# A change to a kernel

A Trainium2 kernel in raw Bass. Each change is traced through the code before it is run; then its result is given, and at the end why.

## The inputs

From the reference program:

~~~python
kernel_name = 'mk_vit_tower_d4_tok_img1024_r4_225faa'
~~~

The reference program's inputs, by name, type and shape:

~~~text
x: float32 [32, 3, 96, 96]
L0_tok_weight: float32 [256, 768]
L0_tok_class_token: float32 [1, 1, 256]
L0_tok_pos_embedding: float32 [1, 1, 256]
L0_attn_Wq: float32 [256, 256]
L0_attn_Wk: float32 [256, 256]
L0_attn_Wv: float32 [256, 256]
L0_attn_u: float32 [16, 16]
L0_attn_v: float32 [16, 16]
L0_attn_Wo: float32 [256, 256]
L0_attn_bo: float32 [256]
L0_ffn_w1: float32 [1024, 256]
L0_ffn_conv_w: float32 [1024, 1, 3]
L0_ffn_conv_b: float32 [1024]
L0_ffn_w2: float32 [256, 1024]
L1_attn_W1: float32 [256, 256]
L1_attn_b1: float32 [256]
L1_attn_W2: float32 [16, 256]
L1_attn_b2: float32 [16]
L1_attn_W3: float32 [16, 256]
L1_attn_b3: float32 [16]
L1_attn_A: float32 [256, 16]
L1_ffn_W1: float32 [4, 256, 1024]
L1_ffn_b1: float32 [4, 1024]
L1_ffn_W2: float32 [4, 1024, 256]
L1_ffn_b2: float32 [4, 256]
L1_ffn_Wu: float32 [256, 1]
L1_ffn_bu: float32 [1]
L2_attn_W_in: float32 [256, 1024]
L2_attn_conv_w: float32 [4, 1, 512]
L2_attn_conv_b: float32 [512]
L2_attn_W_x: float32 [512, 96]
L2_attn_W_dt: float32 [64, 512]
L2_attn_b_dt: float32 [512]
L2_attn_A_log: float32 [512, 16]
L2_attn_D: float32 [512]
L2_attn_W_out: float32 [512, 256]
L2_ffn_router_w: float32 [256, 16]
L2_ffn_gate_w: float32 [16, 256, 256]
L2_ffn_up_w: float32 [16, 256, 256]
L2_ffn_down_w: float32 [16, 256, 256]
L3_attn_w_ln1: float32 [256]
L3_attn_w_ln2: float32 [256]
L3_attn_W_qkvz: float32 [256, 3072]
L3_attn_W_ba: float32 [256, 16]
L3_attn_conv_w: float32 [2048, 4]
L3_attn_dt_bias: float32 [8]
L3_attn_A_log: float32 [8]
L3_attn_gate_norm_w: float32 [128]
L3_attn_W_out: float32 [1024, 256]
L3_attn_W_router: float32 [256, 8]
L3_attn_W_gate_e: float32 [8, 256, 128]
L3_attn_W_up_e: float32 [8, 256, 128]
L3_attn_W_down_e: float32 [8, 128, 256]
L3_ffn_w_ln1: float32 [256]
L3_ffn_Wq: float32 [256, 1024]
L3_ffn_Wkva: float32 [256, 64]
L3_ffn_Wkvb: float32 [32, 512]
L3_ffn_Wo: float32 [1024, 256]
L3_ffn_w_ln2: float32 [256]
L3_ffn_Wgate: float32 [256, 8]
L3_ffn_expert_bias: float32 [8]
L3_ffn_Wg: float32 [8, 256, 128]
L3_ffn_Wu: float32 [8, 256, 128]
L3_ffn_Wd: float32 [8, 128, 256]
L3_ffn_sWg: float32 [1, 256, 128]
L3_ffn_sWu: float32 [1, 256, 128]
L3_ffn_sWd: float32 [1, 128, 256]
~~~

## The kernel

This version passes the check below. Parts that the changes do not touch are left out, as marked.

~~~python
import math
from contextlib import ExitStack
import concourse.bass as bass
import numpy as np
from concourse import mybir
ALU = mybir.AluOpType
ACT = mybir.ActivationFunctionType
F32 = mybir.dt.float32
F32R = mybir.dt.float32r
BF16 = mybir.dt.bfloat16
U32 = mybir.dt.uint32
X = mybir.AxisListType.X
P = 128
B, S, D = 32, 37, 256
G = 3
TT = G * S
NT = 11
T = NT * TT
KC = D // P
NCH = 3
CH = T // NCH
BANK = 512
# ... lines 23 to 38 left out
def bufs(nc, stack):
    def sb(name, shape, dt=F32):
        return stack.enter_context(nc.sbuf_tensor(name, shape, dt))
    def ps(name, shape, dt=F32):
        return stack.enter_context(nc.psum_tensor(name, shape, dt))
    return sb, ps
def chain(eng, sem, at=0):
    n = [0]
    def link(ins):
        n[0] += 1
        ins.then_inc(sem, 1)
        eng.wait_ge(sem, at + n[0] + 1)
    link.count = lambda: n[0]
    return link
# ... lines 53 to 56 left out
def norm_transpose(nc, name, h, xT, ident, eps, center, w_dram=None, w_plus=0.0, x_tok=None, turn=True,
                   loads=(), ahead=(), arms=()):
    with ExitStack() as stack:
        sb, ps = bufs(nc, stack)
# ... lines 61 to 64 left out
        xn = x_tok if x_tok is not None else sb(f"{name}_xn", [TT, NT, D])
# ... lines 66 to 68 left out
        half = sb(f"{name}_half", [TT, NT])
# ... lines 70 to 76 left out
        block = stack.enter_context(nc.Block())
        @block.sync
        def _(sp):
            if w_dram is not None:
                sp.dma_start(w[:, :], w_dram).then_inc(s["w_loaded"], 16)
            for dst, src in loads:
                sp.dma_start(dst, src).then_inc(s["loaded"], 16)
            for dst, src, landed in ahead:
                sp.dma_start(dst, src).then_inc(landed, 16)
            if loads:
                sp.wait_ge(s["loaded"], 16 * len(loads) + 1)
# ... lines 88 to 129 left out
        def _(pool):
            for made in arms:
                arm(nc, made)
            for n, (a, b) in enumerate(halves):
                pool.wait_ge(s["var_ready"], n + 2)
                nc.gpsimd.tensor_tensor(rstd[:, a:b], var[:, a:b], half[:, a:b], ALU.pow).then_inc(s["rstd_ready"], 1)
# ... lines 136 to 172 left out
        sb, ps = bufs(nc, stack)
# ... lines 174 to 186 left out
        add = sb("tok_addend", [TT, NT, D])
        pos = sb("tok_pos", [TT, D])
# ... lines 189 to 191 left out
        half = sb("tok_halfb", [TT, NT])
# ... lines 193 to 201 left out
        block = stack.enter_context(nc.Block())
        @block.sync
        def _(sp):
            sp.dma_start(w[:, :, :], d["tok_w"]).then_inc(s["tok_w_in"], 16)
            for g, (a, b) in enumerate(parts):
                for lo, hi in ROWS:
                    sp.dma_start(x[lo:hi, a:b, :], d["patches"][lo:hi, a:b, :]).then_inc(s[f"tok_x{g}"], 16)
            for lo, hi in ROWS:
                sp.dma_start(add[lo:hi, :, :], d["tok_addend"][lo:hi]).then_inc(s["tok_add_in"], 16)
                sp.dma_start(pos[lo:hi, :], d["tok_pos"][lo:hi]).then_inc(s["tok_add_in"], 16)
# ... lines 212 to 235 left out
        def _(pool):
            pool.wait_ge(s["tok_half"], 2)
            for g, (a, b) in enumerate(parts):
                pool.wait_ge(s["tok_ms"], g + 2)
                nc.gpsimd.tensor_tensor(r[:, a:b], ms[:, a:b], half[:, a:b], ALU.pow).then_inc(s["tok_r"], 1)
                if g == 0:
                    pool.wait_ge(s["tok_add_in"], 65)
                for t in range(a, b):
                    nc.gpsimd.tensor_tensor(h[:, t, :], add[:, t, :], pos[:, :], ALU.add).then_inc(s["tok_base"], 1)
# ... lines 245 to 333 left out
def stage_attn0(nc, d, h, xT, ident):
# ... lines 335 to 337 left out
    W = QG * S
    PG = (H + G - 1) // G
    with ExitStack() as stack:
        sb, ps = bufs(nc, stack)
# ... lines 342 to 378 left out
        block = stack.enter_context(nc.Block())
# ... lines 380 to 617 left out
    pos = np.tile(np.arange(S), G)[None, :]
# ... lines 619 to 630 left out
def stage_ffn0(nc, d, h, xT, ident):
    F = 1024
    FC = F // P
    SP = S + 2
    with ExitStack() as stack:
        sb, ps = bufs(nc, stack)
# ... lines 637 to 661 left out
        acc = [sb(f"f_acc{u}", [P, B + 1, S]) for u in range(2)]
# ... lines 663 to 672 left out
        block = stack.enter_context(nc.Block())
# ... lines 674 to 755 left out
        def _(pool):
            for u in range(2):
                nc.gpsimd.memset(hp[u][:, :, :], 0.0).then_inc(s["f_edge"], 1)
            for g, (a, b) in enumerate(groups):
                pool.wait_ge(s["f_bc2"], g + 2)
                nc.gpsimd.tensor_tensor(act1[:, 0:MP, a * TT:b * TT], act1[:, 0:MP, a * TT:b * TT],
                                        bc[:, a * TT:b * TT].unsqueeze(1).broadcast_to([P, MP, (b - a) * TT]), ALU.mult
                                        ).then_inc(s["f_scaled"], 1)
# ... lines 764 to 870 left out
GROUPS = [(0, 4), (4, 8), (8, NT)]
def linear(sb, name, w_dram, n, bias_dram):
    w = sb(f"{name}_w", [P, KC, n])
    bias = sb(f"{name}_bias", [TT, n])
    return (w, bias, n), [(w[:, :, :], w_dram), (bias[:, :], bias_dram)]
def gate1(nc, d, h, xT, ident, ahead):
    N = 16
    W = D + 2 * N
    with ExitStack() as stack:
        sb, ps = bufs(nc, stack)
# ... lines 881 to 887 left out
        small = norm_small(sb, "g")
        (w, bias, _), loads = linear(sb, "gp", d["g_w"], W, d["g_bias"])
# ... lines 890 to 893 left out
        block = stack.enter_context(nc.Block())
# ... lines 895 to 900 left out
        def _(sp):
            for dst, src in loads:
                sp.dma_start(dst, src).then_inc(s["w_in"], 16)
            for dst, src, landed in ahead:
                sp.dma_start(dst, src).then_inc(landed, 16)
        @block.gpsimd
        def _(pool):
            norm_pool(nc, pool, s, small)
            for g, (a, b) in enumerate(GROUPS[:-1]):
                for t in range(a, b):
                    pool.wait_ge(s["out"], t + 1)
                    nc.gpsimd.tensor_tensor(h[:, t, :], h[:, t, :], ln[:, t, :], ALU.add)
# ... lines 913 to 941 left out
        def _(dve):
# ... lines 943 to 948 left out
            def biased(g):
                a, b = GROUPS[g]
                for t in range(a, b):
                    dve.wait_ge(s["mm"], t + 1)
                    nc.vector.tensor_tensor(pre[:, t, :], room(t), bias[:, :], ALU.add).then_inc(s["pre"], 1)
                dve.wait_ge(s["pre"], b)
                link(nc.vector.tensor_tensor(bc[:, a:b, :], pre[:, a:b, D:D + N], pre[:, a:b, D + N:W], ALU.mult))
                link(nc.vector.tensor_reduce(sm[:, a:b], bc[:, a:b, :], X, ALU.add))
# ... lines 957 to 978 left out
def fresh(nc, stack, names):
    made = {n: nc.alloc_semaphore(n) for n in names.split()}
    nc.all_engine_barrier()
    stack.callback(lambda: nc.clear_and_free_semaphores(list(made.values())))
    return made
HALVES = [(0, 6), (6, NT)]
ACT_TILES = (2, 5, 9)
def norm_dve(nc, dve, s, link, h, xn, small, eps, center, w=None, w_plus=0.0):
    stats, mv, var, half, rstd, shift = small
# ... lines 988 to 1020 left out
def norm_pool(nc, pool, s, small):
    stats, mv, var, half, rstd, shift = small
    for n, (a, b) in enumerate(HALVES):
        pool.wait_ge(s["var"], n + 1)
        nc.gpsimd.tensor_tensor(rstd[:, a:b], var[:, a:b], half[:, a:b], ALU.pow).then_inc(s["rstd"], 1)
def norm_act(nc, act, s, h, xn, small, center):
    stats, mv, var, half, rstd, shift = small
    for t in ACT_TILES:
        n = sum(t >= b for _, b in HALVES)
        if center:
            act.wait_ge(s["shift"], n + 1)
            ins = nc.scalar.activation(xn[:, t, :], h[:, t, :], ACT.Identity, scale=rstd[:, t:t + 1],
                                       bias=shift[:, t:t + 1])
# ... lines 1034 to 1037 left out
def norm_turn(nc, pe, s, xn, ident, at):
# ... lines 1039 to 1050 left out
def norm_small(sb, name):
    return [sb(f"{name}_{n}", shape) for n, shape in (
        ("stats", [TT, NT, 6]), ("mv", [TT, NT, 2]), ("varb", [TT, NT]), ("halfb", [TT, NT]), ("rstdb", [TT, NT]),
        ("shiftb", [TT, NT]))]
NORM_SEMS = "v w_loaded w_ready var rstd shift x_dve x_act turned xt_dve xt_act"
def normed_experts(nc, name, h, acc, xT, ident, eps, center, w_norm, w_plus, w_dram, E, U, FC, gated, layer, extra,
                   loads, up_bias=None, w0=None, w0_in=None):
    I = FC * P
    NU = 2 if gated else 1
    UPW = NU * KC * I
    BW = UPW + FC * D
    biases = up_bias is not None
    WC = BW + (D if biases else 0)
    UP = 3 * FC
    NS = 3
    LAG = 1 if FC > 2 else 2
    RB = min(2, (U + 1) // 2)
    L = E // U - 1
    LEAD = min(2, max(1, U // 2))
    units = [(u, g) for u in range(U) for g in range(3)]
    rw, rbias, RN = layer
    S0 = E - RN if gated else 0
    with ExitStack() as stack:
        sb, ps = bufs(nc, stack)
# ... lines 1075 to 1081 left out
        xn = sb(f"{name}_xn", [TT, NT, D])
        small = norm_small(sb, name)
        wn = sb(f"{name}_wn", [P, KC]) if w_norm is not None else None
        xh, xl = (sb(f"{name}_x{i}b", [P, KC, T + 1], F32R) for i in "hl")
        fetched = w0 is not None
        if not fetched:
            w0, w0_in = sb(f"{name}_wb0", [P, WC]), n["w0_in"]
        w = [w0] + [sb(f"{name}_wb{r}", [P, WC]) for r in range(1, RB)]
        wh = [sb(f"{name}_whb{u}", [P, WC], F32R) for u in range(U)]
        wl = [sb(f"{name}_wlb{u}", [P, WC], F32R) for u in range(U)]
        HW = (LAG + 1) * 4 * TT if LAG == 1 else T
        hh = sb(f"{name}_hh", [P, FC, HW], F32R)
        hl = sb(f"{name}_hl", [P, FC, HW], F32R)
        sg = sb(f"{name}_sg", [P, NS, 4 * TT])
        logits = sb(f"{name}_logits", [TT, NT, RN])
        gates = sb(f"{name}_gatesb", [TT, NT, E])
# ... lines 1098 to 1107 left out
        if biases:
            b1 = sb(f"{name}_b1", [P, E * FC])
            ones = sb(f"{name}_onesb", [1, TT])
            ones_r = sb(f"{name}_onesr", [1, TT], F32R)
        pu = ps(f"{name}_pu", [P, 2, NU, BANK])
        po = ps(f"{name}_po", [P, 4, BANK])
        pz = None if gated else ps(f"{name}_pz", [P, KC, BANK])
        block = stack.enter_context(nc.Block())
        def turned(g, k):
            if g < 2:
                return po[:, KC * g + k, :]
            return pu[:, 1, k, :] if gated else pz[:, k, :]
# ... lines 1120 to 1128 left out
        def slot(t, u, g):
            bank, half = divmod(t - GROUPS[g][0], 2)
# ... lines 1131 to 1154 left out
        def _(pool):
# ... lines 1156 to 1158 left out
            def low(i, u):
                r, q = raw(i, u)
                pool.wait_ge(s[f"wh{r}"], q + 2)
                nc.gpsimd.tensor_tensor(wl[u][:, :], w[r][:, :], wh[u][:, :].bitcast(F32), ALU.subtract
                                        ).then_inc(s[f"split{r}"], 1)
# ... lines 1164 to 1175 left out
        def _(pe):
# ... lines 1177 to 1188 left out
            def up(i, u, g, first=False):
                lo, hi = GROUPS[g]
                N = (hi - lo) * TT
# ... lines 1192 to 1200 left out
                for f in range(FC):
                    m = g * FC + f
                    pe.wait_ge(s["prod"], e * UP + m + 1)
                    for x in range(NU):
                        dst = pu[:, (m + u * UP) % 2, x, 0:N]
                        for k in range(KC):
                            at = (x * KC + k) * I + f * P
                            w_hi, w_lo = wh[u][:, at:at + P], wl[u][:, at:at + P]
                            x_hi, x_lo = xh[:, k, lo * TT:lo * TT + N], xl[:, k, lo * TT:lo * TT + N]
# ... lines 1210 to 1213 left out
            def down(i, u, g, first=False):
# ... lines 1215 to 1219 left out
                for t in range(lo, hi):
# ... lines 1221 to 1227 left out
                    for f in range(FC):
                        at = UPW + f * D
                        w_hi, w_lo = wh[u][:, at:at + D], wl[u][:, at:at + D]
                        o_h = hid_at(u, g) + (t - lo) * TT
                        h_hi, h_lo = (x[:, f, o_h:o_h + TT] for x in (hh, hl))
# ... lines 1233 to 1236 left out
            def turn(i, fresh_x=False):
# ... lines 1238 to 1259 left out
        def _(act):
# ... lines 1261 to 1268 left out
            def main(i, u, m):
                g, f = divmod(m, FC)
                lo, hi = GROUPS[g]
                N = (hi - lo) * TT
# ... lines 1273 to 1278 left out
                else:
                    nc.scalar.activation(sg[:, m % NS, 0:N], src, ACT.Relu, bias=b1[:, span(e * FC + f, 1)]
                                         ).then_inc(s["prod"], 1)
            def high(i, u, m):
                g, f = divmod(m, FC)
                lo, hi = GROUPS[g]
                e = i * U + u
                act.wait_ge(s["prod"], e * UP + m + 3)
                at = hid_at(u, g)
                nc.scalar.activation(hh[:, f, at:at + (hi - lo) * TT], sg[:, m % NS, 0:(hi - lo) * TT], ACT.Copy
                                     ).then_inc(s["high"], 1)
# ... lines 1290 to 1297 left out
            act.wait_ge(w0_in, 16)
            nc.scalar.activation(wh[0][:, 0:UPW], w0[:, 0:UPW], ACT.Copy).then_inc(n["w_hi"], 1)
            if wn is not None:
                act.wait_ge(n["w_ready"], 1)
            for g, (a, b) in enumerate(GROUPS):
                act.wait_ge(n["turned"], KC * (g + 1))
                nc.scalar.activation(xT[:, 1, a * TT:b * TT], turned(g, 1)[:, 0:(b - a) * TT], ACT.Copy,
                                     scale=wn[:, 1:2] if wn is not None else 1.0).then_inc(n["xt_act"], 1)
                end = b * TT + (b == NT)
                act.wait_ge(n["xt_act"], g + 1)
                nc.scalar.activation(xh[:, 1, a * TT:end], xT[:, 1, a * TT:end], ACT.Copy).then_inc(n["xh"], 1)
                act.wait_ge(n["xt_dve"], g + 1)
                nc.scalar.activation(xh[:, 0, a * TT:end], xT[:, 0, a * TT:end], ACT.Copy).then_inc(n["xh"], 1)
                if g == 0:
                    nc.scalar.activation(wh[0][:, UPW:], w0[:, UPW:], ACT.Copy).then_inc(s["wh0"], 1)
# ... lines 1313 to 1316 left out
            def odds():
# ... lines 1318 to 1320 left out
                else:
                    nc.scalar.activation(p[:, :, :], logits[:, :, :], ACT.Sigmoid).then_inc(n["exp"], 1)
# ... lines 1323 to 1334 left out
        def _(dve):
# ... lines 1336 to 1339 left out
            def turn_copy(g):
                a, b = GROUPS[g]
                dve.wait_ge(n["turned"], KC * g + 1)
                nc.vector.tensor_scalar(xT[:, 0, a * TT:b * TT], turned(g, 0)[:, 0:(b - a) * TT],
                                        wn[:, 0:1] if wn is not None else 1.0, None, ALU.mult
                                        ).then_inc(n["xt_dve"], 1)
            def x_low(g):
                a, b = GROUPS[g]
                end = b * TT + (b == NT)
                for k in (1, 0):
                    dve.wait_ge(n["xh"], KC * g + (2 if k == 0 else 1))
                    nc.vector.tensor_tensor(xl[:, k, a * TT:end], xT[:, k, a * TT:end],
                                            xh[:, k, a * TT:end].bitcast(F32), ALU.subtract).then_inc(n["xl"], 1)
            dve.wait_ge(n["armed"], 1)
            nc.vector.nop().then_inc(s["prod"], 1)
            nc.vector.nop().then_inc(s["low"], 2)
            nc.vector.nop().then_inc(s["acc"], 10)
# ... lines 1357 to 1366 left out
            wide = [TT, NT, RN]
            def scores():
                dve.wait_ge(n["logit_mm"], 1)
                nc.vector.tensor_tensor(logits[:, :, :],
                                        po[0:TT, 0, 0:NT * RN].rearrange("p (t e) -> p t e", e=RN),
                                        rbias[:, :].unsqueeze(1).broadcast_to(wide), ALU.add).then_inc(n["logit"], 1)
                dve.wait_ge(n["logit"], 1)
                if gated:
                    link(nc.vector.tensor_reduce(mx[:, :], logits[:, :, :], X, ALU.max))
                    nc.vector.tensor_tensor(p[:, :, :], logits[:, :, :], mx[:, :].unsqueeze(2).broadcast_to(wide),
                                            ALU.subtract).then_inc(n["logit"], 1)
            def picks():
# ... lines 1379 to 1381 left out
                link(nc.vector.tensor_tensor(p[:, :, :], p[:, :, :], mx[:, :].unsqueeze(2).broadcast_to(wide),
# ... lines 1383 to 1390 left out
            def top2():
                dve.wait_ge(n["idx"], 1)
                link(nc.vector.tensor_copy(pick[:, :, :], idx[:, :, 0:2]))
                for k in range(2):
                    last = nc.vector.tensor_tensor(hot[:, :, k, :], pick[:, :, k:k + 1].broadcast_to(wide),
                                                   extra[:, :].unsqueeze(1).broadcast_to(wide), ALU.is_equal)
# ... lines 1397 to 1401 left out
                for k in range(2):
                    last = nc.vector.tensor_tensor(hot[:, :, k, :], hot[:, :, k, :],
                                                   pick[:, :, k:k + 1].broadcast_to(wide), ALU.mult)
                link(last)
                nc.vector.tensor_tensor(gates[:, :, S0:], hot[:, :, 0, :], hot[:, :, 1, :], ALU.add
                                        ).then_inc(n["gates"], 1)
            def turns():
                dve.wait_ge(n["exp"], 1)
                for r in range(E):
                    if r == 0:
                        link(nc.vector.tensor_copy(gw[:, :, :], p[:, :, :]))
                    else:
                        link(nc.vector.tensor_scalar(gw[:, :, :], p[:, :, :], float(E), float(r), ALU.mult, ALU.is_gt))
                        link(nc.vector.tensor_tensor(gw[:, :, :], gw[:, :, :], p[:, :, :], ALU.mult))
                        link(nc.vector.tensor_scalar(gw[:, :, :], gw[:, :, :], 1.0 / (r + 1), None, ALU.mult))
                    dst = gates if r == 0 else gt
                    last = nc.vector.tensor_tensor(dst[:, :, :], gw[:, :, :].broadcast_to([TT, NT, E]),
                                                   extra[:, r:r + 1, :].broadcast_to([TT, NT, E]), ALU.mult)
                    if r:
                        link(last)
                        last = nc.vector.tensor_tensor(gates[:, :, :], gates[:, :, :], gt[:, :, :], ALU.add)
                    if r < E - 1:
                        link(last)
                last.then_inc(n["gates"], 1)
            def add(i, u, g):
                lo, hi = GROUPS[g]
                e = i * U + u
                dve.wait_ge(s["acc"], e * NT + hi)
                for t in range(lo, hi):
                    if (t - lo) % 2 == 0:
                        dve.wait_ge(s["down_mm"], e * NT + min(t + 2, hi) + 1)
                    nc.vector.scalar_tensor_tensor(acc[:, t, :], slot(t, u, g), flat2(gates[:, t:t + 1, span(e, 1)]),
                                                   acc[:, t, :], ALU.mult, ALU.add).then_inc(s["acc"], 1)
                if L and g == 2:
                    nc.vector.nop().then_inc(s[f"used{u}"], 1)
            def unit(i, u, g, before):
                lo, hi = GROUPS[g]
                N = (hi - lo) * TT
                for f in range(FC):
                    m = g * FC + f
                    c = (i * U + u) * UP + m
                    if gated:
                        dve.wait_ge(s["act"], c + 2)
                        nc.vector.tensor_tensor(sg[:, m % NS, 0:N], sg[:, m % NS, 0:N],
                                                pu[:, (m + u * UP) % 2, 1, 0:N], ALU.mult).then_inc(s["prod"], 1)
                    if f == 0 and before is not None and LAG == 2:
                        add(*before)
                    dve.wait_ge(s["high"], c + 2)
                    at = slice(hid_at(u, g), hid_at(u, g) + N)
                    nc.vector.tensor_tensor(hl[:, f, at], sg[:, m % NS, 0:N], hh[:, f, at].bitcast(F32), ALU.subtract
                                            ).then_inc(s["low"], 1)
                if before is not None and LAG == 1:
                    add(*before)
            def turn(i):
                for j, (u, g) in enumerate(units):
                    nxt = ahead(units, i, j, LAG)
                    if i == 0 and S0 and j < 2:
                        (picks, top2)[j]()
                    if i == 0 and S0 and j == 3:
                        dve.wait_ge(n["gates"], 1)
                    if nxt is not None:
                        unit(*nxt, before=(i, u, g))
                    else:
                        add(i, u, g)
            if gated:
                unit(0, 0, 0, None)
                scores()
                unit(0, 0, 1, None)
                if not S0:
                    picks()
                    top2()
                    dve.wait_ge(n["gates"], 1)
            else:
                scores()
                turns()
                unit(0, 0, 0, None)
                dve.wait_ge(n["gates"], 1)
            if acc is not h:
                dve.wait_ge(n["base"], NT)
            turn(0)
            if L > 1:
                with dve.Fori(1, L) as i:
# ... lines 1484 to 1512 stand in the diff
def stage_scan(nc, d, h, xT, ident):
    DI, R, N, K = 512, 64, 16, 4
    C = DI // P
    SP = S + K - 1
    NB = (B + 1) // NCH
    W = C * CH
    with ExitStack() as stack:
        sb, ps = bufs(nc, stack)
        xc = sb("s_xc", [P, NCH, C, CH])
        res = sb("s_res", [P, NCH, C, CH])
        delta = sb("s_delta", [P, NCH, C, CH])
        a = sb("s_a", [P, N, C])
        dd = sb("s_d", [P, C])
        bc_dram = nc.dram_tensor("s_bc", (NCH, N, 2, CH), F32, kind="Internal").ap()
        with ExitStack() as inner:
            sb2, ps2 = bufs(nc, inner)
            w_in = sb2("s_w_in", [P, KC, 2 * DI])
            w_x = sb2("s_w_x", [P, C, R + 2 * N])
            w_dt = sb2("s_w_dt", [R, DI])
            xdbl = sb2("s_xdbl", [R + 2 * N, T])
            cw = sb2("s_cw", [P, C, K])
            cb = sb2("s_cb", [P, C])
            b_dt = sb2("s_b_dt", [P, C])
            norm_transpose(nc, "sn", h, xT, ident, 1e-5, True, loads=[
                (w_in[:, :, :], d["s_w_in"]), (w_x[:, :, :], d["s_w_x"]), (w_dt[:, :], d["s_w_dt"]),
                (cw[:, :, :], d["s_cw"]), (cb[:, :], d["s_cb"]), (b_dt[:, :], d["s_b_dt"]),
                (a[:, :, :], d["s_a"]), (dd[:, :], d["s_d"])])
            s = sems(nc, inner, "s_edge s_u s_log s_px_mm s_x s_tap0 s_taps s_xc_done s_res_done s_dbl_mm s_dbl s_dt_mm "
                                "s_dt s_e s_ln s_v s_a_exp s_bc_out s_dve")
            xp = [sb2(f"s_xp{n}", [P, B + 1, SP]) for n in range(2)]
            acc = [sb2(f"s_acc{n}", [P, B + 1, S]) for n in range(2)]
            e = sb2("s_eb", [P, NCH, C, CH])
            ln = sb2("s_lnb", [P, NCH, C, CH])
            pp = ps2("s_pp", [P, 6, BANK])
            block = inner.enter_context(nc.Block())
            @block.sync
            def _(sp):
                sp.wait_ge(s["s_dbl"], NCH + 1)
                for t in range(NCH):
                    for m in range(2):
                        sp.dma_start(bc_dram[t, :, m, :], xdbl[R + m * N:R + (m + 1) * N, t * CH:(t + 1) * CH]
                                     ).then_inc(s["s_bc_out"], 16)
                sp.wait_ge(s["s_bc_out"], 6 * 16 + 1)
            @block.tensor
            def _(pe):
                for n in range(2 * C * NCH):
                    j, t = divmod(n, NCH)
# ... lines 1560 to 1562 left out
                    for k in range(KC):
                        last = nc.tensor.matmul(pp[:, n % 6, 0:CH], w_in[:, k, j * P:(j + 1) * P],
# ... lines 1565 to 1568 left out
                for t in range(NCH):
                    for c in range(C):
                        last = nc.tensor.matmul(pp[0:R + 2 * N, t, 0:CH], w_x[:, c, :], xc[:, t, c, :],
                                                start=(c == 0), stop=(c == C - 1))
                    last.then_inc(s["s_dbl_mm"], 1)
                for n in range(C * NCH):
                    t, c = divmod(n, C)
# ... lines 1576 to 1581 left out
            def _(act):
                nc.scalar.activation(a[:, :, :], a[:, :, :], ACT.Exp).then_inc(s["s_a_exp"], 1)
                def first_tap(c):
# ... lines 1585 to 1587 left out
                    nc.scalar.activation(acc[c % 2][:, :, :], xp[c % 2][:, :, 0:S], ACT.Identity, scale=cw[:, c, 0:1],
                                         bias=cb[:, c:c + 1]).then_inc(s["s_tap0"], 1)
                first_tap(0)
                for c in range(C):
# ... lines 1592 to 1594 left out
                    nc.scalar.activation(xc[:, :, c, :], acc[c % 2][:, :, :].rearrange("p (t b) j -> p t (b j)", t=NCH),
                                         ACT.Silu).then_inc(s["s_xc_done"], 1)
                for n in range(C * NCH):
                    c, t = divmod(n, NCH)
# ... lines 1599 to 1601 left out
                for t in range(NCH):
                    act.wait_ge(s["s_dbl_mm"], t + 2)
                    nc.scalar.activation(xdbl[:, t * CH:(t + 1) * CH], pp[0:R + 2 * N, t, 0:CH], ACT.Copy
# ... lines 1605 to 1608 left out
                for t in range(NCH):
# ... lines 1610 to 1612 left out
                    nc.scalar.activation(ln[:, t, :, :], e[:, t, :, :], ACT.Ln, bias=1.0).then_inc(s["s_ln"], 1)
            @block.gpsimd
            def _(pool):
                for n in range(2):
                    nc.gpsimd.memset(xp[n][:, :, :], 0.0).then_inc(s["s_edge"], 1)
                for t in range(NCH):
                    pool.wait_ge(s["s_u"], t + 2)
                    lf, ef = (flat2(x[:, t, :, :]) for x in (ln, e))
                    nc.gpsimd.tensor_tensor(lf, lf, ef, ALU.subtract).then_inc(s["s_log"], 1)
# ... lines 1622 to 1674 left out
        with ExitStack() as inner:
            sb2, ps2 = bufs(nc, inner)
            HC, YB, DB = 2, 6, 4
            HW = HC * CH
            units = [(t, c) for t in range(NCH) for c in range(0, C, HC)]
# ... lines 1680 to 1700 left out
            def slot(t, n):
                bank, half = divmod(n - done[t], 2)
                return po[0:TT, bank, half * D:(half + 1) * D]
            def wide(ap):
# ... lines 1705 to 1851 left out
def router(sb, name, w_dram, bias_dram, iota_dram, E):
    layer, loads = linear(sb, name, w_dram, E, bias_dram)
# ... lines 1854 to 1861 left out
def capacity_experts(nc, d, x, xT, layer, tables, w, w_in, w_dram, h, ident):
    E, F, J = 16, 2, 3
    I = F * P
    UPW = 2 * KC * I
    WC = UPW + F * D
    CW = J * PASS
    RB, XB, LEAD = len(w), 4, 4
    w_r, bias_r, _ = layer
    iota, base, sel, ranks, token = tables
    with ExitStack() as stack:
        sb, ps = bufs(nc, stack)
# ... lines 1873 to 1889 left out
        rank = sb("mt_rankb", [TT, NT, 2])
        match = sb("mt_matchb", [TT, 2 * NT, CAP])
        table = sb("mt_tableb", [E, CW])
        rows = sb("mt_rowsb", [P, J, E], U32)
# ... lines 1894 to 1896 left out
        wh = [sb(f"me_wh{b}", [P, WC], F32R) for b in range(3)]
        wl = [sb(f"me_wl{b}", [P, WC], F32R) for b in range(3)]
        xe = [sb(f"me_xe{b}", [P, J, D]) for b in range(XB)]
        xh = [sb(f"me_xh{b}", [P, KC, CW], F32R) for b in range(2)]
        xl = [sb(f"me_xl{b}", [P, KC, CW], F32R) for b in range(2)]
        sg = [sb(f"me_sg{b}", [P, CW]) for b in range(4)]
        hh = [sb(f"me_hh{b}", [P, F, CW], F32R) for b in range(2)]
        hl = [sb(f"me_hl{b}", [P, F, CW], F32R) for b in range(2)]
# ... lines 1905 to 1908 left out
        pu = [ps(f"me_pu{f}", [P, 2, BANK]) for f in range(F)]
        po = ps("me_po", [P, 2 * BANK])
        turned = [pu[0][:, 0, :], pu[0][:, 1, :], pu[1][:, 0, :]]
        block = stack.enter_context(nc.Block())
# ... lines 1913 to 1934 left out
        def _(act):
# ... lines 1936 to 1951 left out
            def high(e, f):
                n = F * e + f
                act.wait_ge(s["me_prod"], n + 2)
                if e >= 2:
                    act.wait_ge(s["me_down_mm"], e - 2 + 2)
                nc.scalar.activation(hh[e % 2][:, f, :], sg[n % 4][:, :], ACT.Copy).then_inc(s["me_high"], 1)
# ... lines 1958 to 1998 left out
        def _(pe):
# ... lines 2000 to 2026 left out
            def turn(e):
# ... lines 2028 to 2037 left out
            def up(e, f):
# ... lines 2039 to 2044 left out
                for m in range(2):
                    dst = pu[f][:, m, 0:CW]
                    for k in range(KC):
                        at = (m * KC + k) * I + f * P
                        w_hi, w_lo = wh[e % 3][:, at:at + P], wl[e % 3][:, at:at + P]
# ... lines 2050 to 2053 left out
            def down(e):
# ... lines 2055 to 2057 left out
                for j in range(J):
                    o = po[0:PASS, j * D:(j + 1) * D]
                    for f in range(F):
                        at = UPW + f * D
                        w_hi, w_lo = wh[e % 3][:, at:at + D], wl[e % 3][:, at:at + D]
# ... lines 2063 to 2151 left out
            def low(e, f):
                n = F * e + f
                dve.wait_ge(s["me_high"], n + 2)
                nc.vector.tensor_tensor(hl[e % 2][:, f, :], sg[n % 4][:, :], hh[e % 2][:, f, :].bitcast(F32),
                                        ALU.subtract).then_inc(s["me_low"], 1)
# ... lines 2157 to 2190 left out
def stage_moe2(nc, d, h, xT, ident):
    E, RB = 16, 8
    with ExitStack() as stack:
        sb, _ = bufs(nc, stack)
        layer, loads = linear(sb, "mp", d["m_router"], E, d["m_zero"])
# ... lines 2196 to 2204 left out
        w_in = [s[f"m_w_in{b}"] for b in range(RB)]
# ... lines 2206 to 2222 left out
def stage_delta(nc, d, h, xT, ident):
    HK, HV, DK, K = 4, 8, 128, 4
    CV = 2 * HK + HV
    NQ = 2 * HK
    SP = S + K - 1
    PAD = T // NCH // S * SP
    W2 = HK * TT
    with ExitStack() as stack:
        sb, ps = bufs(nc, stack)
# ... lines 2232 to 2235 left out
        half = sb("d_half", [TT, HV])
# ... lines 2237 to 2239 left out
        AM, TR, ZR = 4, 4, 3
# ... lines 2241 to 2278 left out
            def _(sp):
                for c in range(2, CV):
                    sp.wait_ge(s["dc_lo"], c)
                    sp.dma_start(w[c % 2][:, :], d["d_w_qkv"][ORDER[c]]).then_inc(s[f"dc_w{c % 2}"], 16)
# ... lines 2283 to 2437 left out
        with ExitStack() as inner:
# ... lines 2439 to 2449 left out
            W = HV * TT
# ... lines 2451 to 2748 left out
            def _(dve):
# ... lines 2750 to 2839 left out
                BETWEEN = {21: (squared, 0), 23: (scaled, 0), 25: (squared, 1), 27: (scaled, 1), 29: (squared, 2),
# ... lines 2841 to 2852 left out
        sb, ps = bufs(nc, stack)
        E = 8
        layer, iota, loads = router(sb, "dr", d["d_router"], d["m_zero"][:, 0:E], d["m_iota"][:, 0:E], E)
# ... lines 2856 to 2876 left out
def stage_mla(nc, d, h, xT, ident):
    H, HD, NOPE = 16, 64, 32
    C = H * HD // P
    with ExitStack() as stack:
        sb, ps = bufs(nc, stack)
# ... lines 2882 to 2933 left out
            def _(act):
                for n, (_, m, _, _) in enumerate(jobs):
                    act.wait_ge(s["lp_mm"], n + 2)
                    if n >= 2:
                        act.wait_ge(s["lp_rot"], n)
                    nc.scalar.activation(raw[n % 2][0:m, :].rearrange("p (t n) -> p t n", t=NCH), pp[0:m, :, 0:CH],
                                         ACT.Copy).then_inc(s["lp_raw"], 1)
                for c in range(C):
                    act.wait_ge(s["lp_k_mm"], c + 2)
                    nc.scalar.activation(kT[:, c, :].rearrange("p (t n) -> p t n", t=NCH),
                                         (pp, pw)[c % 2][:, :, 0:CH], ACT.Copy).then_inc(s["lp_k"], 1)
# ... lines 2945 to 2989 left out
            def _(sp):
                for dst, src in ((wv[:, :], "l_wv"), (wo[:, :, :], "l_wo"), (neg[:, :], "l_neg")):
                    sp.dma_start(dst, d[src]).then_inc(s["la_in"], 16)
            @block.gpsimd
            def _(pool):
                nc.gpsimd.memset(kx[:, :, :, :], 0.0).then_inc(s["la_zero"], 1)
                with pool.Fori(0, NT) as i:
                    pool.wait_ge(s["la_s_mm"], i + 1)
                    nc.gpsimd.tensor_copy(qs[:, :, :], q[:, :, bass.ds(i * TT, TT)]).then_inc(s["la_qs"], 1)
                    pool.wait_ge(s["la_v_mm"], i + 1)
                    nc.gpsimd.tensor_copy(lat[:, :], ckv[0:NOPE, bass.ds(i * TT, TT)]).then_inc(s["la_lat"], 1)
# ... lines 3001 to 3176 left out
        sb, ps = bufs(nc, stack)
        E = 8
        layer, iota, loads = router(sb, "lr", d["l_router"], d["l_bias"], d["m_iota"][:, 0:E], E)
# ... lines 3180 to 3200 left out
    pos, seq = np.arange(TT) % S, np.arange(TT) // S
# ... lines 3202 to 3222 left out
def cols(a, k):
    return a.reshape(k, -1, a.shape[1]).transpose(1, 0, 2)
def rep(a, n=TT):
    return np.broadcast_to(a.reshape(1, -1), (n, a.size))
# ... lines 3227 to 3234 left out
    add = np.zeros((B + 1, S, D), f)
# ... lines 3236 to 3244 left out
        sb, _ = bufs(nc, stack)
        h = sb("h", [TT, NT, D])
        xT = sb("xT", [P, KC, T + 1])
        ident = sb("ident", [P, P])
# ... lines 3249 to 3254 left out
            def _(pool):
                nc.gpsimd.memset(xT[:, :, T:], 0.0)
                nc.gpsimd.memset(ident[:, :], 0.0).then_inc(s["start_zero"], 1)
                pool.wait_ge(s["start_zero"], 2)
                nc.gpsimd.affine_select(out=ident[:, :], in_=ident[:, :], compare_op=ALU.not_equal, fill=1.0,
                                        base=0, pattern=[[-1, P]], channel_multiplier=1).then_inc(s["start_ident"], 1)
                pool.wait_ge(s["start_ident"], 2)
            if h0 is not None:
                @block.sync
                def _(sp):
                    sp.dma_start(h[:, :, :], h0).then_inc(s["start_h0"], 16)
                    sp.wait_ge(s["start_h0"], 17)
# ... lines 3267 to 3274 left out
            def _(sp):
                n = NT - 1
                tiled = flat[0:n * TT, :].rearrange("(t p) d -> p t d", p=TT)
                for lo, hi in ROWS:
                    sp.dma_start(tiled[lo:hi], h[lo:hi, 0:n, :]).then_inc(s["out_written"], 16)
                rest = B * S - n * TT
                for lo, hi in ((0, 64), (64, rest)):
                    sp.dma_start(flat[n * TT + lo:n * TT + hi, :], h[lo:hi, n, :]).then_inc(s["out_written"], 16)
                sp.wait_ge(s["out_written"], 65)
# ... lines 3284 to 3295 left out
~~~

## The check

Each version is built for the chip and then run in the instruction-level simulator with its race detector on. The run must end, and the outputs must be finite and agree with the reference within bounds. A version can fail by a data race, a semaphore race, a deadlock, NaN or inf, wrong values, a read of memory that it has not written, or a refusal by the build. The simulator fills memory that was never written with NaN and refuses most reads of bytes that still belong to an earlier tile.

## Change 1, to the kernel above

~~~diff
--- before.py
+++ after.py
@@ -1484,29 +1484,280 @@
                     turn(i)
             if L:
                 turn(L)
+def turned_experts(nc, d, h, xT, ident, w0, w0_in):
+    E, FC = 4, 8
+    I = FC * P
+    UPW = KC * I
+    WC = UPW + FC * D
+    Q = WC // 4
+    NS = 3
+    TV = B * S
+    COLS = [(0, 4 * TT), (4 * TT, 8 * TT), (8 * TT, TV)]
+    units = [(e, g) for e in range(E) for g in range(NCH)]
+    M = len(units) * FC
+    with ExitStack() as stack:
+        sb, ps = bufs(nc, stack)
+        n = fresh(nc, stack, " ".join(f"e_{x}" for x in (
+            NORM_SEMS + " c_in xh xl z_mm u wh wl w_in up_mm main prod high low down_mm y back added").split()))
+        n = {k[2:]: v for k, v in n.items()}
+        room = sb("e_room", [P, NT * D])
+        xn = room[0:TT, :].rearrange("p (t d) -> p t d", d=D)
+        u, a = room[:, 0:TV], room[:, TV:2 * TV]
+        small = norm_small(sb, "e")
+        xh, xl = (sb(f"e_x{i}b", [P, KC, T + 1], F32R) for i in "hl")
+        wh = [sb(f"e_whb{i}", [P, WC], F32R) for i in range(2)]
+        wl = [sb(f"e_wlb{i}", [P, WC], F32R) for i in range(2)]
+        hh = sb("e_hh", [P, FC, 2 * 4 * TT], F32R)
+        hl = sb("e_hl", [P, FC, 2 * 4 * TT], F32R)
+        sg = sb("e_sg", [P, NS, 4 * TT])
+        gate = sb("e_gate", [P, 2, TV])
+        wu = sb("e_wu", [P, KC, P])
+        rank = sb("e_rank", [P, 2, E, S])
+        b1 = sb("e_b1", [P, E * FC + KC * E + 1])
+        bs = xT
+        acc = ps("e_acc", [P, KC * NCH, BANK])
+        pu = ps("e_pu", [P, 2, BANK])
+        zs = [pu[:, 1, :], acc[:, 0, :], acc[:, 1, :]]
+        block = stack.enter_context(nc.Block())
+        def back(t):
+            b, half = divmod(t, 2)
+            return (pu[:, b, :] if b < 2 else acc[:, b - 2, :])[:, half * D:(half + 1) * D]
+        def turned(g, k):
+            return acc[:, KC * g + k, :]
+        def hid(m):
+            g = units[m // FC][1]
+            at = (m // FC) % 2 * 4 * TT
+            return slice(at, at + COLS[g][1] - COLS[g][0])
+        @block.sync
+        def _(sp):
+            sp.dma_start(wu[:, :, :], d["e_wu"]).then_inc(n["c_in"], 16)
+            sp.dma_start(b1[:, :], d["e_b1"]).then_inc(n["c_in"], 16)
+            sp.dma_start(rank[:, :, :, :], d["e_rank"]).then_inc(n["c_in"], 16)
+            for e in range(1, E):
+                sp.wait_ge(n["wl"], 4 * e)
+                sp.dma_start(w0[:, :], d["e_w"][e]).then_inc(n["w_in"], 16)
+        @block.gpsimd
+        def _(pool):
+            norm_pool(nc, pool, n, small)
+            for e in range(E):
+                for q in range(4):
+                    at = slice(q * Q, (q + 1) * Q)
+                    pool.wait_ge(n["wh"], 4 * e + q + 1)
+                    nc.gpsimd.tensor_tensor(wl[e % 2][:, at], w0[:, at], wh[e % 2][:, at].bitcast(F32), ALU.subtract
+                                            ).then_inc(n["wl"], 1)
+        @block.tensor
+        def _(pe):
+            norm_turn(nc, pe, n, xn, ident, turned)
+            pe.wait_ge(n["c_in"], 48)
+            for g, (lo, hi) in enumerate(COLS):
+                pe.wait_ge(n["xt_dve"], g + 1)
+                pe.wait_ge(n["xt_act"], g + 1)
+                if g == 1:
+                    pe.wait_ge(n["xl"], KC)
+                for k in range(KC):
+                    last = nc.tensor.matmul(zs[g][:, 0:hi - lo], wu[:, k, :], xT[:, k, lo:hi], start=(k == 0),
+                                            stop=(k == KC - 1))
+                last.then_inc(n["z_mm"], 1)
+            def up(i):
+                e, g = units[i]
+                lo, hi = COLS[g]
+                if e == 0:
+                    pe.wait_ge(n["xl"], KC * (g + 1))
+                if g == 0:
+                    pe.wait_ge(n["wl"], 4 * e + 2)
+                for f in range(FC):
+                    m = i * FC + f
+                    if m == 1:
+                        pe.wait_ge(n["u"], 1)
+                    elif m:
+                        pe.wait_ge(n["main"], m - 1)
+                    dst = pu[:, m % 2, 0:hi - lo]
+                    for k in range(KC):
+                        at = k * I + f * P
+                        w_hi, w_lo = wh[e % 2][:, at:at + P], wl[e % 2][:, at:at + P]
+                        x_hi, x_lo = xh[:, k, lo:hi], xl[:, k, lo:hi]
+                        nc.tensor.matmul(dst, w_lo, x_hi, start=(k == 0), stop=False)
+                        nc.tensor.matmul(dst, w_hi, x_lo, start=False, stop=False)
+                        last = nc.tensor.matmul(dst, w_hi, x_hi, start=False, stop=(k == KC - 1))
+                    last.then_inc(n["up_mm"], 1)
+            def down(i):
+                e, g = units[i]
+                lo, hi = COLS[g]
+                if g == 0:
+                    pe.wait_ge(n["wl"], 4 * e + 4)
+                if i == 0:
+                    pe.wait_ge(n["u"], NCH)
+                if e == 0:
+                    pe.wait_ge(n["xl"], KC * NCH)
+                for f in range(FC):
+                    m = i * FC + f
+                    pe.wait_ge(n["low"], m + 1)
+                    for c in range(KC):
+                        dst = acc[:, KC * g + c, 0:hi - lo]
+                        at = UPW + f * D + c * P
+                        w_hi, w_lo = wh[e % 2][:, at:at + P], wl[e % 2][:, at:at + P]
+                        h_hi, h_lo = hh[:, f, hid(m)], hl[:, f, hid(m)]
+                        nc.tensor.matmul(dst, w_hi, h_lo, start=(e == 0 and f == 0), stop=False)
+                        nc.tensor.matmul(dst, w_lo, h_hi, start=False, stop=False)
+                        last = nc.tensor.matmul(dst, w_hi, h_hi, start=False, stop=(e == E - 1 and f == FC - 1))
+                last.then_inc(n["down_mm"], 1)
+            up(0)
+            for i in range(len(units)):
+                if i + 1 < len(units):
+                    up(i + 1)
+                down(i)
+            for t in range(NT):
+                g = min(t // 4, 2)
+                if t % 4 == 0:
+                    pe.wait_ge(n["y"], KC * (g + 1))
+                if t == 0:
+                    pe.wait_ge(n["main"], M)
+                rows = min(TT, TV - t * TT)
+                for c in range(KC):
+                    last = nc.tensor.transpose(back(t)[0:rows, c * P:(c + 1) * P], bs[:, c, t * TT:t * TT + rows],
+                                               ident[:, :])
+                if t % 2 or t == NT - 1:
+                    last.then_inc(n["back"], 1)
+        @block.scalar
+        def _(act):
+            def w_high(e, q):
+                at = slice(q * Q, (q + 1) * Q)
+                nc.scalar.activation(wh[e % 2][:, at], w0[:, at], ACT.Copy).then_inc(n["wh"], 1)
+            act.wait_ge(w0_in, 16)
+            for q in range(4):
+                w_high(0, q)
+            norm_act(nc, act, n, h, xn, small, True)
+            for g, (lo, hi) in enumerate(COLS):
+                act.wait_ge(n["turned"], KC * (g + 1))
+                nc.scalar.activation(xT[:, 1, lo:hi], turned(g, 1)[:, 0:hi - lo], ACT.Copy).then_inc(n["xt_act"], 1)
+                act.wait_ge(n["xt_act"], g + 1)
+                nc.scalar.activation(xh[:, 1, lo:hi], xT[:, 1, lo:hi], ACT.Copy).then_inc(n["xh"], 1)
+                act.wait_ge(n["xt_dve"], g + 1)
+                nc.scalar.activation(xh[:, 0, lo:hi], xT[:, 0, lo:hi], ACT.Copy).then_inc(n["xh"], 1)
+            for g, (lo, hi) in enumerate(COLS):
+                act.wait_ge(n["z_mm"], g + 1)
+                nc.scalar.activation(u[:, lo:hi], zs[g][:, 0:hi - lo], ACT.Sigmoid, bias=b1[:, E * FC + KC * E:]
+                                     ).then_inc(n["u"], 1)
+            def main(m):
+                e, g = units[m // FC]
+                N = COLS[g][1] - COLS[g][0]
+                act.wait_ge(n["up_mm"], m + 1)
+                if m >= NS:
+                    act.wait_ge(n["low"], m - NS + 1)
+                nc.scalar.activation(sg[:, m % NS, 0:N], pu[:, m % 2, 0:N], ACT.Relu,
+                                     bias=b1[:, e * FC + m % FC:e * FC + m % FC + 1]).then_inc(n["main"], 1)
+            def high(m):
+                N = hid(m).stop - hid(m).start
+                act.wait_ge(n["prod"], m + 1)
+                nc.scalar.activation(hh[:, m % FC, hid(m)], sg[:, m % NS, 0:N], ACT.Copy).then_inc(n["high"], 1)
+            for m in range(M):
+                e, g = units[m // FC]
+                main(m)
+                if m % FC:
+                    high(m - 1)
+                if m % FC == FC - 1:
+                    high(m)
+                    if g == 1 and e + 1 < E:
+                        act.wait_ge(n["w_in"], 16 * (e + 1))
+                        if e:
+                            act.wait_ge(n["down_mm"], NCH * e)
+                    if g and e + 1 < E:
+                        w_high(e + 1, 2 * g - 2)
+                        w_high(e + 1, 2 * g - 1)
+        @block.vector
+        def _(dve):
+            link = chain(dve, n["v"], -1)
+            norm_dve(nc, dve, n, link, h, xn, small, 1e-5, True)
+            def turn_copy(g):
+                lo, hi = COLS[g]
+                dve.wait_ge(n["turned"], KC * g + 1)
+                nc.vector.tensor_scalar(xT[:, 0, lo:hi], turned(g, 0)[:, 0:hi - lo], 1.0, None, ALU.mult
+                                        ).then_inc(n["xt_dve"], 1)
+            def x_low(g):
+                lo, hi = COLS[g]
+                for k in (1, 0):
+                    dve.wait_ge(n["xh"], KC * g + (2 if k == 0 else 1))
+                    nc.vector.tensor_tensor(xl[:, k, lo:hi], turned(g, k)[:, 0:hi - lo],
+                                            xh[:, k, lo:hi].bitcast(F32), ALU.subtract).then_inc(n["xl"], 1)
+            turn_copy(0)
+            turn_copy(1)
+            x_low(0)
+            turn_copy(2)
+            x_low(1)
+            x_low(2)
+            def by_seq(x, lo, hi):
+                return x[:, lo:hi].rearrange("p (s j) -> p s j", j=S)
+            def gates(e, lo, hi, steps):
+                wide = [P, (hi - lo) // S, S]
+                over, part = (rank[:, i, e:e + 1, :].broadcast_to(wide) for i in range(2))
+                uu, aa, gg = (by_seq(x, lo, hi) for x in (u, a, gate[:, e % 2, :]))
+                if 0 in steps:
+                    link(nc.vector.scalar_tensor_tensor(aa, uu, float(E), over, ALU.mult, ALU.is_gt))
+                if 1 in steps:
+                    link(nc.vector.tensor_tensor(aa, aa, uu, ALU.mult))
+                if 2 in steps:
+                    link(nc.vector.tensor_tensor(gg, aa, part, ALU.mult))
+            def biased(e, c):
+                b2 = b1[:, E * FC + c * E + e:E * FC + c * E + e + 1]
+                gg = gate[:, e % 2, :]
+                if e == 0:
+                    link(nc.vector.tensor_scalar(bs[:, c, 0:TV], gg, b2, None, ALU.mult))
+                else:
+                    link(nc.vector.scalar_tensor_tensor(bs[:, c, 0:TV], gg, b2, bs[:, c, 0:TV], ALU.mult, ALU.add))
+            def prod(m):
+                e, g = units[m // FC]
+                lo, hi = COLS[g]
+                dve.wait_ge(n["main"], m + 1)
+                nc.vector.tensor_tensor(sg[:, m % NS, 0:hi - lo], sg[:, m % NS, 0:hi - lo], gate[:, e % 2, lo:hi],
+                                        ALU.mult).then_inc(n["prod"], 1)
+            def low(m):
+                N = hid(m).stop - hid(m).start
+                dve.wait_ge(n["high"], m + 1)
+                nc.vector.tensor_tensor(hl[:, m % FC, hid(m)], sg[:, m % NS, 0:N], hh[:, m % FC, hid(m)].bitcast(F32),
+                                        ALU.subtract).then_inc(n["low"], 1)
+            for m in range(M):
+                e, g = units[m // FC]
+                if e == 0 and m % FC == 0:
+                    dve.wait_ge(n["u"], g + 1)
+                    gates(0, *COLS[g], (0, 1, 2))
+                prod(m)
+                if m % FC:
+                    low(m - 1)
+                if m % FC == FC - 1:
+                    low(m)
+                    if g == (0 if e else 2):
+                        biased(e, 0)
+                        biased(e, 1)
+                    if g == 2 and e + 1 < E:
+                        gates(e + 1, 0, TV, (0, 1, 2))
+            for g, (lo, hi) in enumerate(COLS):
+                dve.wait_ge(n["down_mm"], NCH * (E - 1) + g + 1)
+                for c in range(KC):
+                    nc.vector.tensor_tensor(bs[:, c, lo:hi], bs[:, c, lo:hi], acc[:, KC * g + c, 0:hi - lo], ALU.add
+                                            ).then_inc(n["y"], 1)
+            for t in range(0, NT, 2):
+                dve.wait_ge(n["back"], t // 2 + 1)
+                for i in range(t, min(t + 2, NT)):
+                    rows = min(TT, TV - i * TT)
+                    nc.vector.tensor_tensor(h[0:rows, i, :], h[0:rows, i, :], back(i)[0:rows, :], ALU.add
+                                            ).then_inc(n["added"], 1)
 def stage_l1(nc, d, h, xT, ident):
-    E = 4
     with ExitStack() as stack:
         sb, ps = bufs(nc, stack)
         w0 = sb("e_wb0", list(d["e_w"].shape[1:]))
         w0_in = fresh(nc, stack, "e_w0_landed")["e_w0_landed"]
         gate1(nc, d, h, xT, ident, [(w0[:, :], d["e_w"][0], w0_in)])
-        layer, loads = linear(sb, "ep", d["e_wu"], 1, d["e_bu"])
-        turn = sb("e_turn", [TT, E, E])
-        normed_experts(nc, "e", h, h, xT, ident, 1e-5, True, None, 0.0, d["e_w"], E, 2, 8, False, layer, turn,
-                       loads + [(turn[:, :, :], d["e_turn"])], d["e_b1"], w0, w0_in)
+        turned_experts(nc, d, h, xT, ident, w0, w0_in)
 def layout_l1(i, o):
     o["g_w"] = cols(np.concatenate([i[f"L1_attn_W{n}"].T for n in (1, 2, 3)], 1), KC)
     o["g_bias"] = rep(np.concatenate([i[f"L1_attn_b{n}"] for n in (1, 2, 3)]))
-    o["e_wu"] = cols(i["L1_ffn_Wu"], KC)
-    o["e_bu"] = rep(i["L1_ffn_bu"])
-    pos = np.tile(np.arange(S), G)[:, None, None]
-    r, e = np.arange(4)[None, :, None], np.arange(4)[None, None, :]
-    o["e_turn"] = ((pos + r) % 4 == e).astype(np.float32)
-    b2 = np.zeros((4, P, D), np.float32)
-    b2[:, 0] = i["L1_ffn_b2"]
-    o["e_w"] = np.concatenate([up_cols(i["L1_ffn_W1"]), up_cols(i["L1_ffn_W2"]), b2], 2)
-    o["e_b1"] = i["L1_ffn_b1"].reshape(4 * 8, P).T
+    o["e_wu"] = np.repeat(cols(i["L1_ffn_Wu"], KC), P, 2)
+    rank = (np.arange(4)[:, None] - np.arange(S)[None, :]) % 4
+    o["e_rank"] = np.broadcast_to(np.stack([rank, 1.0 / (rank + 1.0)]).astype(np.float32), (P, 2, 4, S))
+    o["e_w"] = np.concatenate([up_cols(i["L1_ffn_W1"]), up_cols(i["L1_ffn_W2"])], 2)
+    o["e_b1"] = np.concatenate([i["L1_ffn_b1"].reshape(4 * 8, P).T,
+                                i["L1_ffn_b2"].reshape(4, KC, P).transpose(2, 1, 0).reshape(P, KC * 4),
+                                rep(i["L1_ffn_bu"], P)], 1)
 def up_cols(w):
     e, k, n = w.shape
     return w.reshape(e, k // P, P, n).transpose(0, 2, 1, 3).reshape(e, P, -1)
~~~

### Trace

1. Hunks in order.
- New `turned_experts`: tensors `room`, `xh/xl`, `wh/wl`, `hh/hl`, `sg`, `gate`, `wu`, `rank`, `b1`. PSUM `acc` takes 6 banks and `pu` 2. `bs` aliases `xT`, and `xn`, `u`, `a` alias `room`. Semaphores come from `fresh`, with bodies for five engines.
- `stage_l1`: calls it in place of `normed_experts`; `w0` takes the new `e_w` shape.
- `layout_l1`: `e_wu` is repeated over 128 columns, `e_rank` is new, `e_w` loses its b2 block, `e_b1` becomes 32+8+1 columns, and `e_turn` and `e_bu` go.

2. Space. PSUM: 6+2 = 8 banks, the whole memory. SBUF bytes per partition: `h` 11264, `xT` 9776, `ident` 512, `w0` 16384, `room` 11264, `small` 528, `xh/xl` 19552, `wh` and `wl` 65536, `hh/hl` 56832, `sg` 5328, `gate` 9472, `wu` 1024, `rank` 1184, `b1` 164. The total is 208820. The Trainium skill's page "SBUF — State Buffer" gives about 208 KiB usable, so about 4,000 bytes remain. The lines after `ident` are left out; no printed line adds a large tensor there.

3. Layout. `cols` of Wu gives [128,2,1], repeated to [128,2,128], matching `wu`. The `e_w` row is 2048+2048 = 4096 = `WC`. W1 index `k*I+f*P` and W2 index `UPW+f*D+c*P` match `up_cols`. b2 sits at `E*FC+c*E+e`, matching the transpose(2,1,0). bu is column 40, and `b1[:, E*FC+KC*E:]` is [P,1].

4. Are the gates the old ones? Old: expert e gets rank r when (pos+r)%4 == e, with weight p for r=0 and otherwise p·(4p>r)/(r+1). New: r = (e−j)%4, `uu*E > over`, times u, times 1/(r+1). For r=0 a positive sigmoid passes the comparison. COLS widths 444, 444, 296 are 12, 12, 8 sequences of 37, so j is the position. Equal.

5. Setup banks. `turned(g,k)` is acc bank 2g+k. `zs[0]` is pu bank 1; `zs[1]` and `zs[2]` are acc banks 0 and 1. Could the z matmul of g=1 overwrite bank 0 while DVE reads it in `x_low(0)`? `if g == 1: pe.wait_ge(n["xl"], KC)` needs both `x_low(0)` subtractions, and those waited on `xh`, hence on ACT's reads. Bank 1 at g=2 is covered by the same wait. `x_low` takes one PSUM and one SBUF input, which VectorE allows.

6. The alias of `room`. Sigmoid writes `u` after `z_mm`, issued behind every transpose of `xn` on PE. The skill's "TensorE: Matmul & The Clock Gate" has matmuls starting and completing in program order, so the `xn` reads are over. `a` is written only after `dve.wait_ge(n["u"], g + 1)`. The alias holds.

7. Constants. Three DMAs raise `c_in` to exactly 48, waited on whole by PE before z. ACT reaches `b1` through `z_mm`, and DVE reaches `rank` and `b1` through `u`. No partial count is used.

8. Weights. e=0: ACT waits `w0_in` 16, four `w_high` raise `wh` to 4, Pool raises `wl` to 4. SP waits `wl` 4 and then overwrites `w0`; its readers ACT and Pool are both finished. ACT needs `w_in` 16 at the end of unit 1, then splits quarters 0,1, and 2,3 after unit 2. For e=1 the buffer `wh[0]` needs `down_mm` ≥ 3, which covers all of expert 0. PE issues `down(2)` before `up(4)`, and ACT has already consumed `up(4)` there, so this cannot lock. `up(3)` needs `wl` 6 and `down(3)` needs 8; ACT supplies them after units 1 and 2, neither needing `up(3)`. The last load, e=3, waits `wl` 12; ACT waits `w_in` 48. One transfer is in flight at a time.

9. `pu` and `sg` loop. m=0 writes bank 0 with no earlier user; m=1 waits `u` 1, freeing `zs[0]`; m=2 waits `main` 1; m=50 waits `main` 49, so 0..48 are done and bank 0 is free. `main(m)` waits `low` m−2, freeing the `sg` slot of m−3. Order for m=7: ACT main(7), high(6), high(7); DVE prod(7), low(6), low(7). Each `high` needs a `prod` issued before the `low` that waits on it; no cycle.

10. Does anything stop `high` of unit i+2 overwriting `hh` half i%2 while `down(i)` reads it? No explicit wait exists. PE issues `up(i+1)`, `down(i)`, `up(i+2)`; `main` of unit i+2 waits `up_mm`, later in PE order than `down(i)`, and by the rule of step 6 that finishes `down(i)`. `high` follows `prod`, which follows `main`; `low` follows `high`. Ordered through PE.

11. Accumulation. `down(0)` waits `u` 3 and `xl` 6, so banks 0..5 are read out. Each (g,c) owns a bank; `start` is true once, at e=0, f=0, and every later matmul adds. No other `first_mm` touches these banks until the output transposes. Widths are even and at most 444.

12. `bs` over `xT`. First write is `biased(0,c)` at the end of e=0, g=2, after `u` 3, so z has read `xT`; ACT's copies were seen through `xh`. `gate[:, 0]` is full by then. For e≥1 biased runs at g=0 with a gate linked over all 1184 columns, before `gates(e+1)` writes the other half. The chain starting at −1 waits exactly n, so same-engine read-after-write is covered.

13. Output. `y` counts 2, 4, 6. t=0..3 use pu banks and wait `main` 96. t=4..7 use acc 0 and 1 after `y` 4; t=8..10 use acc 2 and 3, whose reads finished by `y` 4. `back` rises once per bank, after both halves, so DVE never reads a bank PE is writing. t=10 has 74 rows, tokens 1110..1183. Transposes overwrite, and `first_mm` leaves data of the other half intact. Padding rows of `h` keep finite old values.

14. `norm_dve` and `norm_turn` have left-out lines. Their printed signatures fit, `NORM_SEMS` supplies their names, and `fresh` starts at zero, matching `norm_pool`'s waits n+1.

15. Weighing: no fault found. The riskiest new access is the unwaited reuse of `hh`, closed by `act.wait_ge(n["up_mm"], m + 1)` with PE order; next is the tight SBUF total. The forecast is that the version passes.

Verdict before the run: it passes the check (chance of passing: 83 in 100).

### Result

The version passed the check. It also gave the right result on a Trainium2 chip.

## Why change 1 passed

A near version read memory that it had not written, or went out of bounds:

~~~text
RuntimeError: Attempt to read data for sbuf tensor e_gate (id: 135) accessed memory that's partially uninitialized
~~~

From that version to this one:

~~~diff
--- before.py
+++ after.py
@@ -1726,5 +1726,5 @@
                 if m % FC == FC - 1:
                     low(m)
-                    if g == 0:
+                    if g == (0 if e else 2):
                         biased(e, 0)
                         biased(e, 1)
~~~

The tightest place is the first bias pass. `biased(e, c)` takes `gg = gate[:, e % 2, :]`, all 1184 columns (`TV = B * S`). For expert 0 the gate is filled piecewise: at the head of each unit `gates(0, *COLS[g], (0, 1, 2))` writes columns 0 to 443, then 444 to 887, then 888 to 1183. So the row is complete only once unit 2 has begun. `if g == (0 if e else 2)` delays both `biased(0, c)` calls to the end of unit 2. For later experts `gates(e + 1, 0, TV, (0, 1, 2))` has already filled the whole other half, so g == 0 is early enough.

The near version had `if g == 0:` for every expert. At the end of unit 0 only 444 of the 1184 columns of expert 0's half of `e_gate` held values and 740 did not. The message names `e_gate` as "partially uninitialized". It names no instruction, but this condition is the only differing line; the first such read is likely `biased(0, 0)`.

The deciding rule, no read of unwritten memory, comes from the check and the message; the write order comes from the code. The near version on a chip was not run.

The trace in hindsight. Step 12 decided it: it places the first `biased` at the end of e=0, g=2 and states that the gate half "is full by then", which is exactly what the near version breaks. The recount agrees: 208820 bytes with about 4,000 left, 48 for `c_in`, 96 for `main`, 74 rows at t=10. Step 15 ranked the `hh` reuse and the space total as riskiest and did not list the gate read again. Steps 2 and 14 rested partly on left-out lines (the start-up tensors, `norm_dve`, `norm_turn`); the passing run settles both, and the chip's right result supports the PE-order argument of step 10.

To carry over. When a buffer is filled slice by slice on the first trip and whole on later trips, check that each full-width read on the first trip comes after the last slice's write.
